# Softplus for the step sizes: the final sums move from GpSimd instructions to accumulating DMAs into the DRAM rows, with new semaphores for the stages

A Trainium2 kernel in raw Bass, reviewed for correctness before it was run.

## The reference

~~~python
import numpy as np
import jax
import jax.numpy as jnp
def _softmax(x, axis=-1):
    return jax.nn.softmax(x, axis=axis)
def _gelu(x):
    return jax.nn.gelu(x, approximate=True)
def _silu(x):
    return jax.nn.silu(x)
def _sigmoid(x):
    return jax.nn.sigmoid(x)
def _layernorm(x, axis=-1, eps=1e-05):
    m = jnp.mean(x, axis=axis, keepdims=True)
    v = jnp.var(x, axis=axis, keepdims=True)
    return (x - m) / jnp.sqrt(v + eps)
def _scatter_add(tgt, idx, src, axis=0):
    return tgt.at[idx].add(src)
def _segment_sum(src, seg, n):
    return jax.ops.segment_sum(src, seg, n)
kernel_name = 'mk_adaln_d1_jaxref_r2_789f65'
def setup_inputs(seed: int=0):
    np.random.seed(seed)
    _w = jnp.asarray
    def _L0_attn_setup():
        import jax, jax.numpy as jnp
        import numpy as np
        B, L = (2, 512)
        D_MODEL = 512
        D_STATE = 16
        K = 3
        EXPAND = 1
        D_INNER = D_MODEL * EXPAND
        def _silu(v):
            return v * jax.nn.sigmoid(v)
        def _mamba_fwd(x, W_in, conv_w, W_B, W_C, W_delta, delta_base, W_tau, A_log, W_out):
            residual = x
            z = x @ W_in
            val, gate = jnp.split(z, 2, axis=-1)
            v = jnp.transpose(val, (0, 2, 1))
            v = jax.lax.conv_general_dilated(v, conv_w, window_strides=(1,), padding=[((K - 1) // 2, (K - 1) // 2)], dimension_numbers=('NCH', 'OIH', 'NCH'), feature_group_count=D_INNER)
            val = jnp.transpose(_silu(v), (0, 2, 1))
            B_proj = val @ W_B
            C_proj = val @ W_C
            combined_delta = val @ W_delta + delta_base
            Delta = jax.nn.softplus(combined_delta @ W_tau)
            A = -jnp.exp(A_log)
            dA = Delta[..., None] * A
            A_bar = jnp.exp(dA)
            B_bar = jnp.expm1(dA) / (dA + 1e-06) * Delta[..., None] * B_proj[:, :, None, :]
            def step(h, inp):
                a_t, b_t, c_t, u_t = inp
                h = a_t * h + b_t * u_t[..., None]
                y_t = jnp.sum(h * c_t[:, None, :], axis=-1)
                return (h, y_t)
            h0 = jnp.zeros((x.shape[0], D_INNER, D_STATE), dtype=x.dtype)
            xs = (jnp.moveaxis(A_bar, 1, 0), jnp.moveaxis(B_bar, 1, 0), jnp.moveaxis(C_proj, 1, 0), jnp.moveaxis(val, 1, 0))
            _, ys = jax.lax.scan(step, h0, xs)
            y = jnp.moveaxis(ys, 0, 1)
            out = y * _silu(gate) @ W_out + residual
            return out
        key = jax.random.key(seed)
        ks = jax.random.split(key, 10)
        s = 0.02
        x = jax.random.normal(ks[0], (B, L, D_MODEL), dtype=jnp.float32)
        W_in = jax.random.normal(ks[1], (D_MODEL, 2 * D_INNER), dtype=jnp.float32) * s
        conv_w = jax.random.normal(ks[2], (D_INNER, 1, K), dtype=jnp.float32) * s
        W_B = jax.random.normal(ks[3], (D_INNER, D_STATE), dtype=jnp.float32) * s
        W_C = jax.random.normal(ks[4], (D_INNER, D_STATE), dtype=jnp.float32) * s
        W_delta = jax.random.normal(ks[5], (D_INNER, D_MODEL), dtype=jnp.float32) * s
        delta_base = jax.random.normal(ks[6], (D_MODEL,), dtype=jnp.float32)
        W_tau = jax.random.normal(ks[7], (D_MODEL, D_MODEL), dtype=jnp.float32) * s
        A_log = jnp.tile(jnp.log(jnp.arange(1, D_STATE + 1, dtype=jnp.float32)), (D_MODEL, 1))
        W_out = jax.random.normal(ks[8], (D_INNER, D_MODEL), dtype=jnp.float32) * s
        return {'x': x, 'W_in': W_in, 'conv_w': conv_w, 'W_B': W_B, 'W_C': W_C, 'W_delta': W_delta, 'delta_base': delta_base, 'W_tau': W_tau, 'A_log': A_log, 'W_out': W_out}
    _L0_attn_in = _L0_attn_setup()
    def _L0_ffn_setup():
        import jax, jax.numpy as jnp
        import numpy as np
        B, S, D, E, H, K = (4, 1024, 512, 8, 256, 2)
        key = jax.random.key(seed)
        ks = jax.random.split(key, 11)
        sc = 0.02
        return {'x': jax.random.normal(ks[0], (B, S, D), dtype=jnp.float32), 'gate_W': jax.random.normal(ks[1], (D, E), dtype=jnp.float32) * sc, 'W1': jax.random.normal(ks[2], (E, D, H), dtype=jnp.float32) * sc, 'b1': jnp.zeros((E, H), dtype=jnp.float32), 'W2': jax.random.normal(ks[3], (E, H, D), dtype=jnp.float32) * sc, 'b2': jnp.zeros((E, D), dtype=jnp.float32), 'Ws1': jax.random.normal(ks[4], (D, H), dtype=jnp.float32) * sc, 'bs1': jnp.zeros((H,), dtype=jnp.float32), 'Ws2': jax.random.normal(ks[5], (H, D), dtype=jnp.float32) * sc, 'bs2': jnp.zeros((D,), dtype=jnp.float32), 'route_scale': jnp.ones((), dtype=jnp.float32)}
    _L0_ffn_in = _L0_ffn_setup()
    _L0_c = _w((lambda *s: np.random.randn(*s).astype(np.float32) * 0.05)(4, 512))
    _L0_wmod = _w((lambda *s: np.random.randn(*s).astype(np.float32) * 0.05)(512, 6 * 512) * 512 ** (-0.5))
    _d = {'L0_attn_x': _L0_attn_in['x'], 'L0_attn_W_in': _L0_attn_in['W_in'], 'L0_attn_conv_w': _L0_attn_in['conv_w'], 'L0_attn_W_B': _L0_attn_in['W_B'], 'L0_attn_W_C': _L0_attn_in['W_C'], 'L0_attn_W_delta': _L0_attn_in['W_delta'], 'L0_attn_delta_base': _L0_attn_in['delta_base'], 'L0_attn_W_tau': _L0_attn_in['W_tau'], 'L0_attn_A_log': _L0_attn_in['A_log'], 'L0_attn_W_out': _L0_attn_in['W_out'], 'L0_ffn_gate_W': _L0_ffn_in['gate_W'], 'L0_ffn_W1': _L0_ffn_in['W1'], 'L0_ffn_b1': _L0_ffn_in['b1'], 'L0_ffn_W2': _L0_ffn_in['W2'], 'L0_ffn_b2': _L0_ffn_in['b2'], 'L0_ffn_Ws1': _L0_ffn_in['Ws1'], 'L0_ffn_bs1': _L0_ffn_in['bs1'], 'L0_ffn_Ws2': _L0_ffn_in['Ws2'], 'L0_ffn_bs2': _L0_ffn_in['bs2'], 'L0_ffn_route_scale': _L0_ffn_in['route_scale'], 'L0_c': _L0_c, 'L0_wmod': _L0_wmod}
    _x0 = _d['L0_attn_x']
    _d['L0_attn_x'] = jax.random.normal(jax.random.fold_in(jax.random.key(seed), 1), (4, 2048, 512), dtype=_x0.dtype)
    del _x0
    return _d
def reference(L0_attn_x, L0_attn_W_in, L0_attn_conv_w, L0_attn_W_B, L0_attn_W_C, L0_attn_W_delta, L0_attn_delta_base, L0_attn_W_tau, L0_attn_A_log, L0_attn_W_out, L0_ffn_gate_W, L0_ffn_W1, L0_ffn_b1, L0_ffn_W2, L0_ffn_b2, L0_ffn_Ws1, L0_ffn_bs1, L0_ffn_Ws2, L0_ffn_bs2, L0_ffn_route_scale, L0_c, L0_wmod):
    def _L0_attn_ref(x, W_in, conv_w, W_B, W_C, W_delta, delta_base, W_tau, A_log, W_out):
        import jax, jax.numpy as jnp
        import numpy as np
        B, L = (2, 512)
        D_MODEL = 512
        D_STATE = 16
        K = 3
        EXPAND = 1
        D_INNER = D_MODEL * EXPAND
        def _silu(v):
            return v * jax.nn.sigmoid(v)
        def _mamba_fwd(x, W_in, conv_w, W_B, W_C, W_delta, delta_base, W_tau, A_log, W_out):
            residual = x
            z = x @ W_in
            val, gate = jnp.split(z, 2, axis=-1)
            v = jnp.transpose(val, (0, 2, 1))
            v = jax.lax.conv_general_dilated(v, conv_w, window_strides=(1,), padding=[((K - 1) // 2, (K - 1) // 2)], dimension_numbers=('NCH', 'OIH', 'NCH'), feature_group_count=D_INNER)
            val = jnp.transpose(_silu(v), (0, 2, 1))
            B_proj = val @ W_B
            C_proj = val @ W_C
            combined_delta = val @ W_delta + delta_base
            Delta = jax.nn.softplus(combined_delta @ W_tau)
            A = -jnp.exp(A_log)
            dA = Delta[..., None] * A
            A_bar = jnp.exp(dA)
            B_bar = jnp.expm1(dA) / (dA + 1e-06) * Delta[..., None] * B_proj[:, :, None, :]
            def step(h, inp):
                a_t, b_t, c_t, u_t = inp
                h = a_t * h + b_t * u_t[..., None]
                y_t = jnp.sum(h * c_t[:, None, :], axis=-1)
                return (h, y_t)
            h0 = jnp.zeros((x.shape[0], D_INNER, D_STATE), dtype=x.dtype)
            xs = (jnp.moveaxis(A_bar, 1, 0), jnp.moveaxis(B_bar, 1, 0), jnp.moveaxis(C_proj, 1, 0), jnp.moveaxis(val, 1, 0))
            _, ys = jax.lax.scan(step, h0, xs)
            y = jnp.moveaxis(ys, 0, 1)
            out = y * _silu(gate) @ W_out + residual
            return out
        return _mamba_fwd(x, W_in, conv_w, W_B, W_C, W_delta, delta_base, W_tau, A_log, W_out)
    def _L0_ffn_ref(x, gate_W, W1, b1, W2, b2, Ws1, bs1, Ws2, bs2, route_scale):
        import jax, jax.numpy as jnp
        import numpy as np
        B, S, D, E, H, K = (4, 1024, 512, 8, 256, 2)
        scores = jax.nn.sigmoid(x @ gate_W) * route_scale
        topk_scores, topk_idx = jax.lax.top_k(scores, K)
        topk_w = topk_scores / topk_scores.sum(-1, keepdims=True)
        onehot = jax.nn.one_hot(topk_idx, E, dtype=x.dtype)
        gate_full = jnp.einsum('bsk,bske->bse', topk_w, onehot)
        h = jax.nn.gelu(jnp.einsum('bsd,edh->bseh', x, W1) + b1, approximate=False)
        y = jnp.einsum('bseh,ehd->bsed', h, W2) + b2
        expert_out = jnp.einsum('bse,bsed->bsd', gate_full, y)
        shared = jax.nn.gelu(x @ Ws1 + bs1, approximate=False) @ Ws2 + bs2
        return expert_out + shared
    x = L0_attn_x
    mod = (_silu(L0_c) @ L0_wmod).reshape(L0_c.shape[0], 6, 1, -1)
    sa, ca, ga, sb, cb, gb = (mod[:, 0], mod[:, 1], mod[:, 2], mod[:, 3], mod[:, 4], mod[:, 5])
    ga = (2 * (ga >= 0) - 1) * jnp.maximum(jnp.abs(ga), 0.25)
    gb = (2 * (gb >= 0) - 1) * jnp.maximum(jnp.abs(gb), 0.25)
    h = _layernorm(x, axis=-1) * (1 + ca) + sa
    x = x + ga * _L0_attn_ref(h, L0_attn_W_in, L0_attn_conv_w, L0_attn_W_B, L0_attn_W_C, L0_attn_W_delta, L0_attn_delta_base, L0_attn_W_tau, L0_attn_A_log, L0_attn_W_out)
    h = _layernorm(x, axis=-1) * (1 + cb) + sb
    x = x + gb * _L0_ffn_ref(h, L0_ffn_gate_W, L0_ffn_W1, L0_ffn_b1, L0_ffn_W2, L0_ffn_b2, L0_ffn_Ws1, L0_ffn_bs1, L0_ffn_Ws2, L0_ffn_bs2, L0_ffn_route_scale)
    return x
_drawn_inputs = setup_inputs
def setup_inputs(seed=0):
    import zlib
    import numpy as np
    out = dict(_drawn_inputs(seed))
    spreads = {'L0_ffn_b1': (0.0, 2.0),
     'L0_ffn_b2': (0.0, 2.0),
     'L0_ffn_bs1': (0.0, 2.0),
     'L0_ffn_bs2': (0.0, 1.872)}
    factors = {'L0_attn_W_in': 8.0,
     'L0_attn_conv_w': 8.0,
     'L0_attn_W_B': 8.0,
     'L0_attn_W_C': 8.0,
     'L0_attn_delta_base': 8.0,
     'L0_attn_W_tau': 8.0,
     'L0_attn_A_log': 8.0,
     'L0_attn_W_out': 8.0,
     'L0_ffn_gate_W': 2.915,
     'L0_ffn_W1': 4.164,
     'L0_ffn_W2': 3.9,
     'L0_ffn_Ws1': 2.956,
     'L0_ffn_Ws2': 2.762}
    for name, (base, spread) in spreads.items():
        noise = np.random.default_rng([zlib.crc32(name.encode()), seed]).standard_normal(out[name].shape)
        drawn = base * np.exp(spread * noise) if base else spread * noise
        out[name] = jnp.asarray(drawn.astype(out[name].dtype))
    for name, factor in factors.items():
        out[name] = (out[name] * factor).astype(out[name].dtype)
    return out
~~~

## The kernel before

This version passed the check below.

Parts that the change does not touch are left out, as marked.

~~~python
from contextlib import ExitStack
import numpy as np
import concourse.bass as bass
from concourse import mybir
ALU = mybir.AluOpType
ACT = mybir.ActivationFunctionType
F32 = mybir.dt.float32
BF16 = mybir.dt.bfloat16
AX_X = mybir.AxisListType.X
P = 128
BANK = 512
LN_EPS = 1e-5
DA_EPS = float(np.float32(1e-6))
DELTA_HI = 1e18
INV_GUARD = 1e-18
NO_SCORE = 3e38
Y_CAP = 1e9
def adaln_mamba_moe(nc, x, W_val, W_gate, taps, W_BC, W_deltaT, delta_base, W_tau, A_log, W_out, gate_W, W1, b1, W2, b2,
                    route_scale, cT, wmod, ident, onehot, out):
    NB, L, D = x.shape
    G = D // P
    N = A_log.shape[1]
    T = BANK
    TPB = T // P
    TB = 2 * T
    NQ = NB * L // T
    NK = NQ // 2
    NU = NK * G
    NC = NU * N
    QPB = L // T
    E = gate_W.shape[1]
    EX = E + 1
    HID = W1.shape[3]
    HT = HID // P
    MODS = wmod.shape[1] // D
    M_SA, M_CA, M_GA, M_SB, M_CB, M_GB = range(6)
    WIN = 2 * N
    BROW = 64
    AW = 3 * G
    AWB = 3
    HB = 6
    EXPERTS = (E,) + tuple(range(E))
    GROUPS = ((0, 1, 2), (3, 4, 5), (6, 7, 8))
    x_flat = x.rearrange("b l d -> (b l) d")
    out_flat = out.rearrange("b l d -> (b l) d")
    def dram(name, shape, dt=F32):
        return nc.dram_tensor(name, shape, dt).ap()
# ... lines 48 to 53 left out
    b_d = dram("b_parts", [NK, 3, N, TB], BF16)
    delta_d = dram("delta_rows", [NK, G, P, TB])
    u_d = dram("u_rows", [NK, G, P, TB])
    gate_d = dram("gate_rows", [NK, G, P, TB])
# ... lines 58 to 60 left out
    with ExitStack() as ctx:
        ctx.enter_context(nc.allow_non_contiguous_dma(reason="tables and slices of blocks"))
        def sb(name, shape, dt=F32):
            return ctx.enter_context(nc.sbuf_tensor(name, shape, dt))
        def sem(name):
            return ctx.enter_context(nc.semaphore(name))
# ... lines 67 to 69 left out
        ps = ctx.enter_context(nc.psum_tensor("ps", [P, 8, BANK], F32))
        JOB_BANK, JOB_BANKS, X_BANK = 0, 4, 4
# ... lines 72 to 134 left out
        wout = w1r[:].rearrange("p e k h -> p (e k h)").rearrange("p (k d) -> p k d", k=G)
        pre, lnw, tt1 = hTv, xa[:], uu[:]
        hidf = hid[:].rearrange("p s h t -> p (s h t)")
        stage = [x1[:], hf[:], hidf[:, 0:4 * T].rearrange("p (g t) -> p g t", g=4),
# ... lines 139 to 160 left out
        NH = 2 * NQ
# ... lines 162 to 171 left out
        LOADS = 9
        with nc.Block() as block:
# ... lines 174 to 260 left out
            def _(dve):
# ... lines 262 to 273 left out
                dve.wait_ge(halo_v, 3)
                v.tensor_scalar(hx[0:NH, :], hx[0:NH, :], hmom[:, 0:1], hspread[:, 1:2], ALU.subtract,
                                ALU.mult).then_inc(halo_v, 1)
                dve.wait_ge(mod_mm, 1)
                for m, add in enumerate((0.0, 1.0, 0.0, 0.0, 1.0, 0.0)):
                    done(v.tensor_scalar(mrow[0:NB, m, :], ps[0:NB, m, :], add, None, ALU.add))
                dve.wait_ge(setup_v, 6)
                for i, m in enumerate((M_GA, M_GB)):
# ... lines 282 to 284 left out
                for i in range(2):
                    done(v.tensor_scalar(signs[0:NB, i, :], signs[0:NB, i, :], -1.0, None, ALU.add))
                    done(v.tensor_scalar(mags[0:NB, i, :], mags[0:NB, i, :], 0.25, None, ALU.max))
                dve.wait_ge(setup_v, 14)
# ... lines 289 to 309 left out
                n = 4
                for step_, (m, op) in enumerate(((M_CA, ALU.mult), (M_SA, ALU.add))):
                    if step_:
                        dve.wait_ge(halo_v, n)
# ... lines 314 to 321 left out
                v.memset(halo[:, :, 0:NQ:QPB], 0.0)
                v.memset(halo[:, :, NQ + QPB - 1:NH:QPB], 0.0).then_inc(halo_v, 1)
                dve.wait_ge(base_mm, 1)
                done(v.tensor_copy(tau_bias[:], ps[:, 5, 0:G]))
                assert n + 1 == 5 + 4 * G
                dve.wait_ge(halo_val, 1)
                dve.wait_ge(ld, 16 * LOADS)
                for side in range(2):
                    done(v.tensor_tensor(vhalo[:, :, side * NQ:(side + 1) * NQ],
                                         ps[:, 6, 0:G * NH].rearrange("p (g i) -> p g i", g=G)[:, :, side * NQ:(side + 1) * NQ],
                                         tapc[:, 2 * side, :].unsqueeze(2).broadcast_to([P, G, NQ]), ALU.mult))
                dve.wait_ge(setup_v, count[0])
        u_ld = [sem("unit_loaded_0"), sem("unit_loaded_1")]
        C_ld = [sem("C_loaded_0"), sem("C_loaded_1")]
        B_ld = [sem("B_loaded_0"), sem("B_loaded_1")]
        nr_ln, nr_exp, nr_product, nr_minus, nrd_done = (
            sem("nrd_ln"), sem("nrd_exp"), sem("nrd_product"), sem("nrd_minus"), sem("nrd_done"))
        us_ld = [sem("u_loaded_0"), sem("u_loaded_1")]
        gate_ld, gy_st = sem("gate_loaded"), sem("gated_y_stored")
        sq_done, ln_done, inv_done, th_done, abar_done = (
            sem("square_done"), sem("ln_done"), sem("inverse_done"), sem("tanh_done"), sem("abar_done"))
        thinv_done, hC_done = sem("tanh_times_inverse_done"), sem("hC_done")
        B_ready, uB_done, p1_done, pw_done, bu_done, scan_done = (
            sem("B_ready"), sem("uB_done"), sem("abar_plus_1_done"), sem("weighted_done"), sem("bu_done"), sem("scan_done"))
        y_summed, y_gated, carry_done = sem("y_summed"), sem("y_gated"), sem("carry_done")
        a_stat, a_sqrt, a_rstd, a_shift, a_xn = (
            sem("a_stats"), sem("a_sqrt"), sem("a_rstd"), sem("a_shift"), sem("a_normalized"))
        tap_left, conv_done, b_split = sem("tap_left"), sem("conv_done"), sem("b_split")
        ax_ld = [sem("a_x_loaded_0"), sem("a_x_loaded_1")]
        aw_ld = [sem(f"a_weight_{i}_loaded") for i in range(AWB)]
        mm_t, mm_gate, mm_val, mm_p, mm_bc = sem("mm_t"), sem("mm_gate"), sem("mm_val"), sem("mm_p"), sem("mm_bc")
        ev_t, ev_gate, ev_val, ev_p, ev_bc = sem("ev_t"), sem("ev_gate"), sem("ev_val"), sem("ev_p"), sem("ev_bc")
        silu_u, silu_g = sem("silu_u"), sem("silu_gate")
        a_abs, a_exp, a_relu, a_t, a_corr, a_ln, a_log1p, delta_done = (
            sem("a_abs"), sem("a_exp"), sem("a_relu"), sem("a_rounded"), sem("a_correction"), sem("a_ln"), sem("a_log1p"),
            sem("delta_done"))
        st_gate, st_c, st_b, st_h, st_delta, st_u = (
            sem("gate_stored"), sem("c_stored"), sem("b_stored"), sem("h_stored"), sem("delta_stored"), sem("u_stored"))
        h_ld, gy_ld, wo_ld, b2_ld, g_st = (
            sem("h_loaded"), sem("gated_y_loaded"), sem("w_out_loaded"), sem("b2_loaded"), sem("gates_stored"))
        x1_ld, out_st = [sem(f"x1_tile_{i}_loaded") for i in range(TPB)], [sem(f"out_tile_{i}_stored") for i in range(TPB)]
        gb_ld = [sem("gate_rows_loaded_0"), sem("gate_rows_loaded_1")]
        w1_ld = [sem("w1_loaded_0"), sem("w1_loaded_1")]
        w2_ld = [sem(f"w2_loaded_{i}") for i in range(3)]
        mm_out, mm_t2, mm_log, mm_gT, mm_w1, mm_w2 = (
            sem("mm_out"), sem("mm_t2"), sem("mm_log"), sem("mm_gT"), sem("mm_w1"), sem("mm_w2"))
        ev_out, ev_t2, ev_log, ev_gT, ev_w1, ev_w2 = (
            sem("ev_out"), sem("ev_t2"), sem("ev_log"), sem("ev_gT"), sem("ev_w1"), sem("ev_w2"))
        f_dga, f_stat, f_sqrt, f_rstd, f_shift, f_xn, f_top, f_gates, gelu_done, gated_hid = (
            sem("f_diagonal"), sem("f_stats"), sem("f_sqrt"), sem("f_rstd"), sem("f_shift"), sem("f_normalized"), sem("f_top_steps"),
            sem("f_gates"), sem("gelu_done"), sem("gated_hidden"))
        NF = 6
        NS = len(stage)
        fold_ld, fold_st = [sem(f"fold_loaded_{i}") for i in range(NS)], [sem(f"fold_stored_{i}") for i in range(NS)]
        fold_rows, fold_done, fold_b2, fold_b2st = sem("fold_rows"), sem("fold_done"), sem("fold_b2"), sem("fold_b2_stored")
        def fold_src(i):
            b, j = divmod(i, NF)
            if j == 0:
                return W_out, woutg_d[b], G
            lo, hi = 2 * (j - 1), min(2 * j, EX)
            return (W2[lo:hi].rearrange("e p h d -> p e h d"), w2g_d[b, lo:hi].rearrange("e p h d -> p e h d"), HT * (hi - lo))
        def has(q):
            return 0 <= q < NQ
        def aw_consumed(i):
            q, j = divmod(i, AW)
            return (mm_val, mm_gate, mm_p)[j // G], G * q + j % G + 1
        def carries(c):
            u = unit(c)
            kept = L // TB - 1
            whole, part = divmod(u // G, L // TB)
            return whole * kept * G * N + part * G * N + c % (G * N) + 1
        def sums(c):
            return (N - 1) * (c // N) + c % N
# ... lines 395 to 398 left out
        WINDOWS = range(-3, NQ + 3)
        def sync_slot(sp, H, r):
# ... lines 401 to 414 left out
                    src = wdt_d[j - 2 * G]
                sp.dma_start(aw[:, i % AWB, :], src).then_inc(aw_ld[i % AWB], 16)
            def load_w1(q, p):
                if not has(q):
                    return
                i = EX * q + p
                ge(sp, mm_w1, 2 * (i - 1))
                if p < 2:
                    sp.wait_ge(mm_out, TPB * (q + 1))
                sp.dma_start(w1r[:, i % 2], W1[EXPERTS[p]]).then_inc(w1_ld[i % 2], 16)
            def load_w2(q, grp):
                if not has(q):
                    return
                ge(sp, mm_w2, 12 * q + 4 * grp)
                for p in GROUPS[grp]:
                    sp.dma_start(w2r[:, p % 3], w2g_d[q // QPB, EXPERTS[p]]).then_inc(w2_ld[p % 3], 16)
            def load_gate_row(q, e):
                if not has(q):
                    return
                if e < 2:
                    sp.wait_ge(g_st, 16 * (q + 1))
                ge(sp, gated_hid, 8 * q + e - 1)
                sp.dma_start(gbc[:, e % 2, :], g_d[q, e, :].partition_broadcast(P)).then_inc(gb_ld[e % 2], 16)
            def store_half(dst, q, g0, g1, src):
                return sp.dma_start(dst[q // 2, g0:g1, :, (q % 2) * T:(q % 2 + 1) * T].rearrange("g p t -> p g t"), src)
            if 0 <= c + 1 < NC:
                k, n = (c + 1) // (G * N), (c + 1) % N
                ge(sp, hC_done, c)
                if (c + 1) % (G * N) == 0:
                    sp.wait_ge(st_c, 16 * (2 * k + 2))
                sp.dma_start(Cb[:, (c + 1) % 2, :], c_d[k, n, :].partition_broadcast(P)).then_inc(C_ld[(c + 1) % 2], 16)
            def load_unit(u):
                k, g = divmod(u, G)
                if g == 0:
                    sp.wait_ge(st_delta, 64 * k + 48)
                if g == 2:
                    sp.wait_ge(st_delta, 64 * (k + 1))
                ge(sp, abar_done, N * (u - 1))
                sp.dma_start(delta[:, u % 2, :], delta_d[k, g]).then_inc(u_ld[u % 2], 16)
            if r in (1, 17) and 0 <= c // N + 1 < NU and (c // N + 1) % G:
                load_unit(c // N + 1)
            if r in (8, 24) and 0 <= c // N + 1 < NU:
                u = c // N + 1
                if u % G == 0:
                    sp.wait_ge(st_u, 32 * (u // G + 1))
                ge(sp, uB_done, N * (u - 1))
                sp.dma_start(us[:, u % 2, :], u_d[u // G, u % G]).then_inc(us_ld[u % 2], 16)
            if r == 24 and H % 2 and 0 <= (H + 1) // 2 < NK:
                k = (H + 1) // 2
                sp.wait_ge(st_b, 16 * (2 * k + 2))
                ge(sp, B_ready, G * N * (k - 1))
                lo = BROW * (k % 2)
                sp.dma_start(Brow[lo:lo + 3 * N, :], b_d[k].rearrange("j n t -> (j n) t")).then_inc(B_ld[k % 2], 16)
            if r in (2, 18) and 0 <= c // N - 1 < NU:
                u = c // N - 1
                sp.wait_ge(y_gated, u + 1)
                sp.dma_start(gy_d[u // G, u % G], gy[:]).then_inc(gy_st, 16)
            if r in (10, 26) and 0 <= c // N < NU:
                u = c // N
                ge(sp, gy_st, 16 * u)
                if u + 1 < NU:
                    sp.wait_ge(nr_minus, u + 2)
                    sp.wait_ge(nrd_done, u + 2)
                if u % G == 0:
                    sp.wait_ge(st_gate, 16 * (2 * (u // G) + 2))
                sp.dma_start(gy[:], gate_d[u // G, u % G]).then_inc(gate_ld, 16)
            if r == 31:
                load_aw(qn, 3)
            if r == 0:
                load_aw(qa, 4)
# ... lines 485 to 508 left out
            if r == 7:
                load_aw(qa, 7)
                load_aw(qa, 8)
                load_w1(qf, 0)
                load_w1(qf, 1)
            if r == 8:
                load_aw(qa, 9)
                load_aw(qa, 10)
            if r == 9:
                load_aw(qa, 11)
            if r == 10:
                if has(qa):
                    sp.wait_ge(silu_g, qa + 1)
                    store_half(gate_d, qa, 0, G, xa[:]).then_inc(st_gate, 16)
            half = slice((qa % 2) * T, (qa % 2 + 1) * T)
            if r == 11:
                load_aw(qn, 0)
                load_aw(qn, 1)
                load_aw(qn, 2)
            if r == 13:
                if has(qa):
                    sp.wait_ge(ev_bc, qa + 1)
                    sp.dma_start(c_d[qa // 2, :, half], bct[N:2 * N, :]).then_inc(st_c, 16)
            if r == 14 and has(qa):
                sp.wait_ge(b_split, 5 * (qa + 1))
                sp.dma_start(b_d[qa // 2, :, :, half].rearrange("j n t -> n j t"), b_parts).then_inc(st_b, 16)
            if r in (14, 15, 16, 17, 18, 19):
                load_w1(qf, r - 12)
            if r == 16 and has(qf):
                sp.wait_ge(ev_gT, qf + 1)
                sp.dma_start(g_d[qf], gT).then_inc(g_st, 16)
                load_gate_row(qf, 0)
                load_gate_row(qf, 1)
            if r in (18, 21) and has(qa):
                gp = r // 21
                sp.wait_ge(delta_done, 2 * qa + gp + 1)
                store_half(delta_d, qa, 2 * gp, 2 * gp + 2, pre[:, 2 * gp:2 * gp + 2, :]).then_inc(st_delta, 16)
            if r in (18, 19, 22, 23, 24):
                load_gate_row(qf, {18: 2, 19: 3, 22: 4, 23: 5, 24: 6}[r])
            if r == 19 and H % 2 and 0 <= (H + 1) // 2 < NK:
                load_unit(G * ((H + 1) // 2))
            if r in (19, 21) and has(qn):
                part = r // 21
                ge(sp, delta_done, 2 * qn - 1 + part)
                lo = qn * T + part * 2 * P
                sp.dma_start(xa[:, 2 * part:2 * part + 2, :],
                             x_flat[lo:lo + 2 * P, :].rearrange("(t p) d -> p t d", p=P)).then_inc(ax_ld[part], 16)
            if r == 23:
                load_w2(qf, 1)
            if r == 24:
                load_w1(qf, 8)
            if r == 28:
                if has(qx):
                    ge(sp, mm_w1, 2 * EX * qx)
                    if qx == 0:
                        for i in range(NS):
                            n_st = len(range(i, NF * NB, NS))
                            sp.wait_ge(fold_st[i], 16 * n_st)
                        sp.wait_ge(fold_b2st, 16 * NB)
                    sp.dma_start(wout, woutg_d[qx // QPB]).then_inc(wo_ld, 16)
                    sp.wait_ge(st_h, 16 * (qx + 1))
                    sp.dma_start(hf[:], h_d[qx]).then_inc(h_ld, 16)
            if r == 30:
                load_gate_row(qf, 7)
                load_w2(qf, 2)
            if r == 31:
                if has(qn):
                    sp.wait_ge(ev_t, G * (qn + 1))
                    sp.dma_start(h_d[qn], hTv).then_inc(st_h, 16)
            f = c + 8
            if 0 <= f < 2 * NF * NB + 4:
                if f % 2 == 0 and f // 2 < NF * NB:
                    i = f // 2
                    if i % NF == 0:
                        b = i // NF
                        ge(sp, fold_done, i)
                        ge(sp, fold_b2, b)
# ... lines 586 to 600 left out
        def act_window(act, H, w):
# ... lines 602 to 607 left out
                if c % N == 0:
                    act.wait_ge(nrd_done, u + 1)
                ge(act, pw_done, c - 5)
                s.activation(inv[:, c % 6, :], nrd[:, u % 2, :], ACT.Square, bias=1.0,
                             scale=kappa[:, c % N, u % G:u % G + 1]).then_inc(sq_done, 1)
            def log(c):
                act.wait_ge(sq_done, c + 1)
                s.activation(inv[:, c % 6, :], inv[:, c % 6, :], ACT.Ln, bias=consts[:, 1:2]).then_inc(ln_done, 1)
            def exps(c):
                u = unit(c)
                act.wait_ge(ln_done, c + 1)
                s.activation(inv[:, c % 6, :], inv[:, c % 6, :], ACT.Exp, scale=-1.0).then_inc(inv_done, 1)
                ge(act, thinv_done, c - 1)
                s.activation(th[:, c % 2, :], delta[:, u % 2, :], ACT.Tanh,
                             scale=halfA[:, c % N, u % G:u % G + 1]).then_inc(th_done, 1)
                ge(act, scan_done, c - 3)
                s.activation(abar[:, c % 4, :], delta[:, u % 2, :], ACT.Exp,
                             scale=negA[:, c % N, u % G:u % G + 1]).then_inc(abar_done, 1)
            def take_t(q, gs):
                if has(q):
                    ge(act, st_delta, 32 * q)
                    for g in gs:
                        act.wait_ge(mm_t, G * q + g + 1)
                        s.activation(hTv[:, g, :], ps[:, bank_of["t", q, g], :], ACT.Identity,
                                     bias=col(q // QPB, M_SA, g), scale=col(q // QPB, M_CA, g)).then_inc(ev_t, 1)
            def take_gate(q, ms):
                if has(q):
                    for m in ms:
                        act.wait_ge(mm_gate, G * q + m + 1)
                        s.activation(xa[:, m, :], ps[:, bank_of["gate", q, m], :], ACT.Identity).then_inc(ev_gate, 1)
            def take_val(q, ms):
                if has(q):
                    ge(act, st_u, 16 * q)
                    ge(act, a_log1p, 2 * q)
                    for m in ms:
                        act.wait_ge(mm_val, G * q + m + 1)
                        o, middle = ps[:, bank_of["val", q, m], :], tapc[:, 1, m:m + 1]
                        s.activation(uu[:, m, 1:T - 1], o[:, 1:T - 1], ACT.Identity, scale=middle).then_inc(ev_val, 1)
                        s.activation(uu[:, m, 0:1], o[:, 0:1], ACT.Identity, scale=middle,
                                     bias=vhalo[:, m, q:q + 1]).then_inc(ev_val, 1)
                        s.activation(uu[:, m, T - 1:T], o[:, T - 1:T], ACT.Identity, scale=middle,
                                     bias=vhalo[:, m, NQ + q:NQ + q + 1]).then_inc(ev_val, 1)
            def silu_of_u(q):
                if has(q):
                    act.wait_ge(conv_done, G * (q + 1))
                    s.activation(uu[:], uu[:], ACT.Silu).then_inc(silu_u, 1)
            def silu_of_gate(q):
                if has(q):
                    act.wait_ge(ev_gate, G * (q + 1))
                    s.activation(xa[:], xa[:], ACT.Silu).then_inc(silu_g, 1)
            def softplus_exp(q, gp):
                if has(q):
                    part = slice(2 * gp, 2 * gp + 2)
                    act.wait_ge(ev_p, G * q + 2 * gp + 2)
                    act.wait_ge(st_gate, 16 * (q + 1))
                    s.activation(lnw[:, part, :], pre[:, part, :], ACT.Abs).then_inc(a_abs, 1)
                    act.wait_ge(a_abs, 2 * q + gp + 1)
                    s.activation(lnw[:, part, :], lnw[:, part, :], ACT.Exp, scale=-1.0).then_inc(a_exp, 1)
                    s.activation(pre[:, part, :], pre[:, part, :], ACT.Relu).then_inc(a_relu, 1)
            def softplus_ln(q, gp):
                if has(q):
                    part = slice(2 * gp, 2 * gp + 2)
                    act.wait_ge(a_corr, 2 * q + gp + 1)
                    s.activation(lnw[:, part, :], lnw[:, part, :], ACT.Ln, bias=1.0).then_inc(a_ln, 1)
            def take_t2(q, gs):
                if has(q):
                    for g in gs:
# ... lines 675 to 964 left out
        def dve_slot(dve, H, r):
# ... lines 966 to 976 left out
            def times_abar(c):
                if 0 <= c < NC:
                    dve.wait_ge(abar_done, c + 1)
                    dve.wait_ge(uB_done, c + 1)
                    v.scalar_tensor_tensor(X(c), abar[:, c % 4, :], 1.0, X(c), ALU.add, ALU.mult).then_inc(p1_done, 1)
            def times_weight(c):
                if 0 <= c < NC:
# ... lines 984 to 988 left out
            def times_ratio(c):
                if 0 <= c < NC:
                    u = unit(c)
                    dve.wait_ge(pw_done, c + 1)
                    v.scalar_tensor_tensor(X(c), nrd[:, u % 2, :], inv_kappa[:, c % N, u % G:u % G + 1], X(c), ALU.add,
                                           ALU.mult).then_inc(bu_done, 1)
            def scan(c):
                if 0 <= c < NC:
# ... lines 997 to 1004 left out
                    v.tensor_tensor_scan(hs[:, c % 3, :], abar[:, c % 4, :], X(c),
                                         0.0 if first else carry[:, u % G, c % N:c % N + 1], ALU.mult, ALU.add).then_inc(scan_done, 1)
            def tile_stats(src, st, sm, tts):
                for tt in tts:
# ... lines 1009 to 1016 left out
            def add_x1(kind, q, i, done, taken_):
                if has(q):
                    dve.wait_ge(done, i + 1)
                    j = i - (4 if kind == "out" else 12) * q
                    v.tensor_tensor(x1[:, j % TPB, :], ps[:, bank_of[kind, q, j], :], x1[:, j % TPB, :], ALU.add).then_inc(taken_, 1)
            def rounded(q, gp):
                if has(q):
                    part = slice(2 * gp, 2 * gp + 2)
                    dve.wait_ge(a_exp, 2 * q + gp + 1)
                    dve.wait_ge(st_u, 16 * (q + 1))
                    dve.wait_ge(mm_bc, q + 1)
                    v.tensor_scalar(tt1[:, part, :], lnw[:, part, :], 1.0, -1.0, ALU.add, ALU.add).then_inc(a_t, 1)
            def take_p(q, g):
                if has(q):
                    dve.wait_ge(st_h, 16 * (q + 1))
                    dve.wait_ge(mm_p, G * q + g + 1)
                    v.tensor_scalar(pre[:, g, :], ps[:, bank_of["p", q, g], :], tau_bias[:, g:g + 1], DELTA_HI, ALU.add,
                                    ALU.min).then_inc(ev_p, 1)
            def convolve(q, m):
                if has(q):
# ... lines 1037 to 1039 left out
                    v.scalar_tensor_tensor(uu[:, m, 1:T], o[:, 0:T - 1], tapc[:, 0, m:m + 1], uu[:, m, 1:T], ALU.mult,
                                           ALU.add).then_inc(tap_left, 1)
                    dve.wait_ge(tap_left, i)
                    v.scalar_tensor_tensor(uu[:, m, 0:T - 1], o[:, 1:T], tapc[:, 2, m:m + 1], uu[:, m, 0:T - 1], ALU.mult,
                                           ALU.add).then_inc(conv_done, 1)
            def split_b(q):
                if has(q):
# ... lines 1047 to 1054 left out
                    for j in range(3):
                        step(v.tensor_copy(b_parts[:, j, :], o))
                        if j < 2:
                            step(v.tensor_tensor(o, o, b_parts[:, j, :], ALU.subtract))
            def top_two(q):
                n = [0]
# ... lines 1061 to 1069 left out
                for tt in range(TPB):
                    step(v.max(best[:, tt, :], sco[:, tt, :]), tt == TPB - 1)
                step(v.tensor_reduce(chosen[:, :, 0:2], best[:, :, 0:2].unsqueeze(3), AX_X, ALU.add))
                for tt in range(TPB):
                    step(v.match_replace(rest[:, tt, :], chosen[:, tt, :], sco[:, tt, :], 0.0), tt == TPB - 1)
                step(v.scalar_tensor_tensor(score, score, rs_sb[:, 0:1], rest[:], ALU.mult, ALU.subtract))
                step(v.tensor_reduce(gsum[:], score, AX_X, ALU.add))
                step(v.reciprocal(gsum[:], gsum[:]))
                assert n[0] == 13
# ... lines 1079 to 1149 left out
        def pool_slot(pool, H, r):
            gp_ = nc.gpsimd
            c = WIN * H + r
            qa, qn, qf, qp = H + 2, H + 3, H - 2, H - 3
            def times_C(c):
                if 0 <= c < NC:
                    u = unit(c)
                    pool.wait_ge(scan_done, c + 1)
                    pool.wait_ge(C_ld[c % 2], 16 * (c // 2 + 1))
                    if (u // G) % (L // TB) + 1 < L // TB:
                        gp_.tensor_copy(carry[:, u % G, c % N:c % N + 1], hs[:, c % 3, TB - 1:TB]).then_inc(carry_done, 1)
                        pool.wait_ge(carry_done, carries(c))
                    if c % N == 0:
                        ge(pool, y_gated, u)
                    gp_.tensor_tensor(hs[:, c % 3, :] if c % N else ysum[:], hs[:, c % 3, :], Cb[:, c % 2, :],
                                      ALU.mult).then_inc(hC_done, 1)
            def add_to_y(c):
                if 0 <= c < NC and c % N:
                    pool.wait_ge(hC_done, c + 1)
                    if c % N > 1:
                        pool.wait_ge(y_summed, 16 * sums(c - 1))
                    gp_.dma_start(ysum[:], hs[:, c % 3, :], accum_op=ALU.add).then_inc(y_summed, 16)
            def gate_y(u):
                if 0 <= u < NU:
                    pool.wait_ge(y_summed, 16 * (N - 1) * (u + 1))
                    pool.wait_ge(gate_ld, 16 * (u + 1))
                    gp_.tensor_tensor(gy[:], ysum[:], gy[:], ALU.mult).then_inc(y_gated, 1)
            def weight(c):
                if 0 <= c < NC:
                    u = unit(c)
                    pool.wait_ge(inv_done, c + 1)
                    pool.wait_ge(th_done, c + 1)
                    gp_.tensor_tensor(inv[:, c % 6, :], inv[:, c % 6, :], th[:, c % 2, :], ALU.mult).then_inc(thinv_done, 1)
            def shift_of(rstd, mom, sm, i):
                gp_.tensor_tensor(rstd[:, :, 1], mom[:, :, 0], rstd[:, :, 0], ALU.mult).then_inc(sm, 1)
                pool.wait_ge(sm, 2 * i + 1)
                gp_.tensor_scalar(rstd[:, :, 1], rstd[:, :, 1], -1.0, 0.0, ALU.mult, ALU.add).then_inc(sm, 1)
            def normalize(dst, src, rstd, done):
                for tt in range(TPB):
                    ins = gp_.tensor_scalar(dst[:, tt, :], src[:, tt, :], rstd[:, tt, 0:1], rstd[:, tt, 1:2], ALU.mult, ALU.add)
                ins.then_inc(done, 1)
            def gating(q, p):
                if has(q):
                    e = EXPERTS[p]
                    pool.wait_ge(gelu_done, EX * q + p + 1)
                    pool.wait_ge(gb_ld[e % 2], 16 * (4 * q + e // 2 + 1))
                    gp_.tensor_tensor(hidden(p), hidden(p), gbc[:, e % 2, :].unsqueeze(1).broadcast_to([P, HT, T]),
                                      ALU.mult).then_inc(gated_hid, 1)
            def correction(q, gp):
                if has(q):
                    part = slice(2 * gp, 2 * gp + 2)
                    pool.wait_ge(a_t, 2 * q + gp + 1)
                    gp_.tensor_tensor(tt1[:, part, :], tt1[:, part, :], lnw[:, part, :], ALU.subtract).then_inc(a_corr, 1)
            def log1p(q, gp):
                if has(q):
                    part = slice(2 * gp, 2 * gp + 2)
                    pool.wait_ge(a_ln, 2 * q + gp + 1)
                    gp_.tensor_tensor(lnw[:, part, :], lnw[:, part, :], tt1[:, part, :], ALU.subtract).then_inc(a_log1p, 1)
            def softplus(q, gp):
                if has(q):
                    part = slice(2 * gp, 2 * gp + 2)
                    pool.wait_ge(a_relu, 2 * q + gp + 1)
                    pool.wait_ge(a_log1p, 2 * q + gp + 1)
                    gp_.tensor_tensor(pre[:, part, :], pre[:, part, :], lnw[:, part, :], ALU.add).then_inc(delta_done, 1)
            def newton(u, place):
                if 0 <= u < NU:
                    if place == 0:
                        pool.wait_ge(nr_exp, u + 1)
                        ge(pool, gy_st, 16 * (u - 1))
                        gp_.tensor_tensor(gy[:], delta[:, u % 2, :], nrd[:, u % 2, :], ALU.mult).then_inc(nr_product, 1)
                    if place == 1:
                        pool.wait_ge(nr_product, u + 1)
                        gp_.tensor_scalar(gy[:], gy[:], 1.0, -2.0, ALU.mult, ALU.add).then_inc(nr_minus, 1)
                    if place == 2:
                        pool.wait_ge(nr_minus, u + 1)
                        gp_.tensor_tensor(nrd[:, u % 2, :], nrd[:, u % 2, :], gy[:], ALU.mult).then_inc(nrd_done, 1)
            if r in (1, 17):
                gate_y(c // N - 1)
            times_C(c - 1)
            if r in (7, 8, 9):
                newton(c // N + 1, r - 7)
            if r in (25, 26, 27):
                newton(c // N + 1, r - 25)
            if r == 10 and has(qf):
                pool.wait_ge(f_rstd, qf + 1)
                shift_of(rstdF, momF, f_shift, qf)
                pool.wait_ge(f_shift, 2 * qf + 2)
                normalize(xn, x1, rstdF, f_xn)
            if r in (14, 15):
                correction(qa, r - 14)
            if r == 16:
                log1p(qa, 0)
            if r == 17:
                softplus(qa, 0)
            if r == 20:
                softplus(qa, 1)
            if r in (18, 19):
                gating(qf, r - 17)
            if r == 19:
                log1p(qa, 1)
            if r in (22, 23, 24):
                gating(qf, r - 19)
            if r in (29, 30):
                gating(qf, r - 23)
            if r == 31:
                gating(qf, 8)
            weight(c + 2)
            add_to_y(c - 1)
            f = c + 6
            if 0 <= f < 2 * NF * NB:
                i, part = divmod(f, 2)
                _, _, w = fold_src(i)
                lo, hi = 2 * part, min(2 * part + 2, w)
                if part == 0:
                    pool.wait_ge(fold_ld[i % NS], 16 * (i // NS + 1))
                    if i % NF == 0:
                        pool.wait_ge(fold_rows, 32 * (i // NF + 1))
                        ge(pool, fold_b2st, 16 * (i // NF))
                        gp_.tensor_tensor(fold_b2g, b2g[:], gbc[0:EX, 1, :], ALU.mult).then_inc(fold_b2, 1)
                if lo < hi:
                    row = gbc[:, 0 if i % NF == 0 else 1, :].unsqueeze(1).broadcast_to([P, hi - lo, T])
                    ins = gp_.tensor_tensor(stage[i % NS][:, lo:hi, :], stage[i % NS][:, lo:hi, :], row, ALU.mult)
                    if hi == w:
                        ins.then_inc(fold_done, 1)
        with nc.Block() as block:
            @block.sync
            def _(sp):
                for H in WINDOWS:
                    for r in range(WIN):
                        sync_slot(sp, H, r)
                for tt in range(TPB):
                    sp.wait_ge(out_st[tt], 16 * NQ)
            @block.scalar
            def _(act):
                for H in WINDOWS:
                    for w in range(WIN // 4):
                        act_window(act, H, w)
            @block.tensor
            def _(pe):
                for H in WINDOWS:
                    for r in range(WIN):
                        pe_slot(pe, H, r)
# ... lines 1292 to 1296 left out
            @block.gpsimd
            def _(pool):
                for H in WINDOWS:
                    for r in range(WIN):
                        pool_slot(pool, H, r)
def kernel(**inputs):
    import numpy as _np
# ... lines 1304 to 1307 left out
    NB, L, D = a["L0_attn_x"].shape
    E, _, H = a["L0_ffn_W1"].shape
    G = D // 128
# ... lines 1311 to 1316 left out
    laid = {
# ... lines 1318 to 1336 left out
        "onehot": _np.tile(_np.eye(a["L0_attn_A_log"].shape[1], dtype=_np.float32), (3, 1)).astype(
# ... lines 1338 to 1341 left out
    for name, arr in laid.items():
        arr = c(arr)
        arrays[f"in_{name}"] = arr
        args.append(nc.dram_tensor(f"in_{name}", arr.shape, _mybir.dt.from_np(arr.dtype), kind="ExternalInput").ap())
    args.append(nc.dram_tensor("out_0", a["L0_attn_x"].shape, _mybir.dt.float32, kind="ExternalOutput").ap())
# ... lines 1347 to 1350 left out
~~~

## The change

The step size is softplus, built as relu plus the log of one plus exp(-|x|) plus a rounding correction. The two GpSimd additions per half-block that assembled it are removed. SP stores the relu part to `delta_d` as soon as it exists, and GpSimd then issues two accumulating DMAs that add the correction and the log onto the same rows. This frees GpSimd time, and the readers of the rows and the buffers that are used again wait on the new completion semaphores.

~~~diff
--- before.py
+++ after.py
@@ -351,11 +351,11 @@
         aw_ld = [sem(f"a_weight_{i}_loaded") for i in range(AWB)]
         mm_t, mm_gate, mm_val, mm_p, mm_bc = sem("mm_t"), sem("mm_gate"), sem("mm_val"), sem("mm_p"), sem("mm_bc")
         ev_t, ev_gate, ev_val, ev_p, ev_bc = sem("ev_t"), sem("ev_gate"), sem("ev_val"), sem("ev_p"), sem("ev_bc")
         silu_u, silu_g = sem("silu_u"), sem("silu_gate")
-        a_abs, a_exp, a_relu, a_t, a_corr, a_ln, a_log1p, delta_done = (
-            sem("a_abs"), sem("a_exp"), sem("a_relu"), sem("a_rounded"), sem("a_correction"), sem("a_ln"), sem("a_log1p"),
-            sem("delta_done"))
+        a_abs, a_exp, a_relu, a_t, a_corr, a_ln = (
+            sem("a_abs"), sem("a_exp"), sem("a_relu"), sem("a_rounded"), sem("a_correction"), sem("a_ln"))
+        st_corr, st_ln = sem("correction_added"), [sem("log_added_0"), sem("log_added_1")]
         st_gate, st_c, st_b, st_h, st_delta, st_u = (
             sem("gate_stored"), sem("c_stored"), sem("b_stored"), sem("h_stored"), sem("delta_stored"), sem("u_stored"))
         h_ld, gy_ld, wo_ld, b2_ld, g_st = (
             sem("h_loaded"), sem("gated_y_loaded"), sem("w_out_loaded"), sem("b2_loaded"), sem("gates_stored"))
@@ -444,12 +444,10 @@
                     sp.wait_ge(st_c, 16 * (2 * k + 2))
                 sp.dma_start(Cb[:, (c + 1) % 2, :], c_d[k, n, :].partition_broadcast(P)).then_inc(C_ld[(c + 1) % 2], 16)
             def load_unit(u):
                 k, g = divmod(u, G)
-                if g == 0:
-                    sp.wait_ge(st_delta, 64 * k + 48)
-                if g == 2:
-                    sp.wait_ge(st_delta, 64 * (k + 1))
+                if g % 2 == 0:
+                    sp.wait_ge(st_ln[g // 2], 32 * (k + 1))
                 ge(sp, abar_done, N * (u - 1))
                 sp.dma_start(delta[:, u % 2, :], delta_d[k, g]).then_inc(u_ld[u % 2], 16)
             if r in (1, 17) and 0 <= c // N + 1 < NU and (c // N + 1) % G:
                 load_unit(c // N + 1)
@@ -538,19 +536,19 @@
                 sp.wait_ge(ev_gT, qf + 1)
                 sp.dma_start(g_d[qf], gT).then_inc(g_st, 16)
                 load_gate_row(qf, 0)
                 load_gate_row(qf, 1)
-            if r in (18, 21) and has(qa):
-                gp = r // 21
-                sp.wait_ge(delta_done, 2 * qa + gp + 1)
+            if r in (14, 15) and has(qa):
+                gp = r - 14
+                sp.wait_ge(a_relu, 2 * qa + gp + 1)
                 store_half(delta_d, qa, 2 * gp, 2 * gp + 2, pre[:, 2 * gp:2 * gp + 2, :]).then_inc(st_delta, 16)
             if r in (18, 19, 22, 23, 24):
                 load_gate_row(qf, {18: 2, 19: 3, 22: 4, 23: 5, 24: 6}[r])
             if r == 19 and H % 2 and 0 <= (H + 1) // 2 < NK:
                 load_unit(G * ((H + 1) // 2))
             if r in (19, 21) and has(qn):
                 part = r // 21
-                ge(sp, delta_done, 2 * qn - 1 + part)
+                ge(sp, st_ln[part], 16 * qn)
                 lo = qn * T + part * 2 * P
                 sp.dma_start(xa[:, 2 * part:2 * part + 2, :],
                              x_flat[lo:lo + 2 * P, :].rearrange("(t p) d -> p t d", p=P)).then_inc(ax_ld[part], 16)
             if r == 23:
@@ -637,9 +635,9 @@
                         s.activation(xa[:, m, :], ps[:, bank_of["gate", q, m], :], ACT.Identity).then_inc(ev_gate, 1)
             def take_val(q, ms):
                 if has(q):
                     ge(act, st_u, 16 * q)
-                    ge(act, a_log1p, 2 * q)
+                    ge(act, st_corr, 32 * q)
                     for m in ms:
                         act.wait_ge(mm_val, G * q + m + 1)
                         o, middle = ps[:, bank_of["val", q, m], :], tapc[:, 1, m:m + 1]
                         s.activation(uu[:, m, 1:T - 1], o[:, 1:T - 1], ACT.Identity, scale=middle).then_inc(ev_val, 1)
@@ -1198,20 +1196,21 @@
             def correction(q, gp):
                 if has(q):
                     part = slice(2 * gp, 2 * gp + 2)
                     pool.wait_ge(a_t, 2 * q + gp + 1)
-                    gp_.tensor_tensor(tt1[:, part, :], tt1[:, part, :], lnw[:, part, :], ALU.subtract).then_inc(a_corr, 1)
-            def log1p(q, gp):
-                if has(q):
-                    part = slice(2 * gp, 2 * gp + 2)
+                    gp_.tensor_tensor(tt1[:, part, :], lnw[:, part, :], tt1[:, part, :], ALU.subtract).then_inc(a_corr, 1)
+            def delta_rows(q, gp):
+                return delta_d[q // 2, 2 * gp:2 * gp + 2, :, (q % 2) * T:(q % 2 + 1) * T].rearrange("g p t -> p g t")
+            def add_correction(q, gp):
+                if has(q):
+                    pool.wait_ge(a_corr, 2 * q + gp + 1)
+                    pool.wait_ge(st_delta, 16 * (2 * q + gp + 1))
+                    gp_.dma_start(delta_rows(q, gp), tt1[:, 2 * gp:2 * gp + 2, :], accum_op=ALU.add).then_inc(st_corr, 16)
+            def add_log(q, gp):
+                if has(q):
                     pool.wait_ge(a_ln, 2 * q + gp + 1)
-                    gp_.tensor_tensor(lnw[:, part, :], lnw[:, part, :], tt1[:, part, :], ALU.subtract).then_inc(a_log1p, 1)
-            def softplus(q, gp):
-                if has(q):
-                    part = slice(2 * gp, 2 * gp + 2)
-                    pool.wait_ge(a_relu, 2 * q + gp + 1)
-                    pool.wait_ge(a_log1p, 2 * q + gp + 1)
-                    gp_.tensor_tensor(pre[:, part, :], pre[:, part, :], lnw[:, part, :], ALU.add).then_inc(delta_done, 1)
+                    pool.wait_ge(st_corr, 16 * (2 * q + gp + 1))
+                    gp_.dma_start(delta_rows(q, gp), lnw[:, 2 * gp:2 * gp + 2, :], accum_op=ALU.add).then_inc(st_ln[gp], 16)
             def newton(u, place):
                 if 0 <= u < NU:
                     if place == 0:
                         pool.wait_ge(nr_exp, u + 1)
@@ -1236,26 +1235,24 @@
                 pool.wait_ge(f_shift, 2 * qf + 2)
                 normalize(xn, x1, rstdF, f_xn)
             if r in (14, 15):
                 correction(qa, r - 14)
-            if r == 16:
-                log1p(qa, 0)
-            if r == 17:
-                softplus(qa, 0)
-            if r == 20:
-                softplus(qa, 1)
             if r in (18, 19):
                 gating(qf, r - 17)
-            if r == 19:
-                log1p(qa, 1)
             if r in (22, 23, 24):
                 gating(qf, r - 19)
             if r in (29, 30):
                 gating(qf, r - 23)
             if r == 31:
                 gating(qf, 8)
             weight(c + 2)
             add_to_y(c - 1)
+            if r in (15, 16):
+                add_correction(qa, r - 15)
+            if r == 17:
+                add_log(qa, 0)
+            if r == 20:
+                add_log(qa, 1)
             f = c + 6
             if 0 <= f < 2 * NF * NB:
                 i, part = divmod(f, 2)
                 _, _, w = fold_src(i)
~~~

## The check

The check is the build for the chip, then a run in the instruction-level simulator with its race detector on. The run must end, and the outputs must be finite and agree with the reference within bounds. The ways it can end:

A. it passes
B. a data race: two accesses to the same memory (SBUF, PSUM or DRAM) that nothing orders, a PSUM bank conflict among them
C. a semaphore race: a wait that different increments can meet, or an increment or clear that is not ordered with a wait and can change what the wait sees
D. deadlock or hang: instructions wait on each other for ever, whether the build finds the cycle, the simulator stops, or the run times out
E. NaN or inf turns up in an output or on the way
F. wrong values: finite, but they differ from the reference by more than the check allows
G. a read of memory that was never written or still holds another tile's data, or an access out of bounds
H. the build refuses the kernel: no space, an operand or instruction that the hardware rules do not allow, or a check of the builder such as low-precision accumulation
I. the chip stops the program with an error

## The review, before the run

**Chain for one half-block (q, gp).** SP stores relu to `delta_d` (`st_delta` += 16). GpSimd adds `tt1` (`st_corr` += 16), then adds `lnw` (`st_ln[gp]` += 16). All three touch the same DRAM bytes, so each step must see the one before it complete.

**Least trusted: `st_delta` and `st_corr`, shared by both halves.**
- SP issues the store for gp=0 at r=14 and for gp=1 at r=15. At H=-2 it waits between them only on `a_relu` >= 2q+2. ACT produces that from `ev_p`, `st_gate` and `a_abs`, so nothing there depends on the first store landing.
- GpSimd at r=15 runs `pool.wait_ge(st_delta, 16 * (2 * q + gp + 1))`. For q=0, gp=0 that is 16, while both stores may be in flight and the total can reach 32.
- By the Trainium skill's DMA page, a DMA posts its 16 as separate per-engine completions, and DMAs from one issuer do not complete in FIFO order. Nine increments from gp=0 and seven from gp=1 meet the wait, and the accumulate may start on rows whose relu has not landed.
- `st_corr` repeats the pattern. `add_correction(q, 0)` goes out at r=15 and `add_correction(q, 1)` at r=16, with no `st_corr` wait between them.
- `add_log(q, 0)` at r=17 waits for 16(2q+1), which a mix of both corrections can meet. Two read-modify-writes of the same rows could then overlap.
- GpSimd's `y_summed` waits in between count other DMAs. At H=-2 there are none of them.
- The gp=1 waits, 16(2q+2), need every increment and are sound.
- The old code avoided this. Its stores sat at r=18 and r=21, and the 64k+48 wait ran on SP at r=19, before the fourth store was issued. Elsewhere in-flight slots have their own semaphores (`ax_ld`, `aw_ld`, `w2_ld`, `x1_ld`). The first exposure is qa=0, at H=-2.

**Checked and safe.**
- `st_ln` is split by half. `load_unit` waits 32(k+1), which is q=2k and q=2k+1. Block q+1 cannot increment early, because its x load first waits `ge(sp, st_ln[part], 16 * qn)`.
- `xa` (`lnw`) is overwritten by that x load, on matching slices, only after `add_log` finished reading.
- `uu` (`tt1`) is next written by `take_val`, behind `ge(act, st_corr, 32 * q)`, the full count of earlier blocks.
- `pre` (`hTv`) is next written by `take_t`, behind `st_delta` 32q, also a full count.
- The in-place Ln waits `a_corr`, so `correction` has read `lnw` first. `add_correction` waits `a_corr` before its DMA reads `tt1`.
- Deadlock: SP at r=14 and r=15 now waits for relu. GpSimd at those slots already waited for the exp and rounding just upstream, and the needed C rows, gate store and weights go out earlier. At r=19 and r=21 SP waits for GpSimd r=17 and r=20, which need nothing later from SP in the visible code.
- Shapes: `delta_rows` is [P, 2, T] like its source. All operands are fp32 and the accumulate is issued from GpSimd, as the hardware requires.
- Numerics: `correction` is now e - t, so relu + (e - t) + ln(1 + t) is the same sum. For very negative x it gives 0 + e + 0. Where relu is large, the lost bits are below its last place.
- The visible uses of `a_log1p` and `delta_done` are all replaced.

The ambiguous waits also leave the DRAM accesses unordered, so a data-race report is the main alternative failure. A pass would need the detector to treat DMAs on one queue as completing in order.

A 0.12, B 0.09, C 0.72, D 0.03, E 0.005, F 0.015, G 0.005, H 0.01, I 0.005.

Forecast: C

## The result

The version failed with a semaphore race.

~~~text
SemaphoreRace: Pool (I-28891) waits for semaphore $192 delta_stored >= 16, which can be met by SP (I-344) (incremented it to 16) and also by SP (I-346) (incremented it to 32): on hardware the wait may pass after either.
~~~

## The repair

A later version passed the same check. Against the failing version:

~~~diff
--- before.py
+++ after.py
@@ -348,21 +348,22 @@
             sem("a_stats"), sem("a_sqrt"), sem("a_rstd"), sem("a_shift"), sem("a_normalized"))
         tap_left, conv_done, b_split = sem("tap_left"), sem("conv_done"), sem("b_split")
         ax_ld = [sem("a_x_loaded_0"), sem("a_x_loaded_1")]
         aw_ld = [sem(f"a_weight_{i}_loaded") for i in range(AWB)]
         mm_t, mm_gate, mm_val, mm_p, mm_bc = sem("mm_t"), sem("mm_gate"), sem("mm_val"), sem("mm_p"), sem("mm_bc")
         ev_t, ev_gate, ev_val, ev_p, ev_bc = sem("ev_t"), sem("ev_gate"), sem("ev_val"), sem("ev_p"), sem("ev_bc")
         silu_u, silu_g = sem("silu_u"), sem("silu_gate")
         a_abs, a_exp, a_relu, a_t, a_corr, a_ln = (
             sem("a_abs"), sem("a_exp"), sem("a_relu"), sem("a_rounded"), sem("a_correction"), sem("a_ln"))
-        st_corr, st_ln = sem("correction_added"), [sem("log_added_0"), sem("log_added_1")]
-        st_gate, st_c, st_b, st_h, st_delta, st_u = (
-            sem("gate_stored"), sem("c_stored"), sem("b_stored"), sem("h_stored"), sem("delta_stored"), sem("u_stored"))
+        st_delta, st_corr = [sem("relu_stored_0"), sem("relu_stored_1")], [sem("correction_added_0"), sem("correction_added_1")]
+        st_ln = [sem("log_added_0"), sem("log_added_1")]
+        st_gate, st_c, st_b, st_h, st_u = (
+            sem("gate_stored"), sem("c_stored"), sem("b_stored"), sem("h_stored"), sem("u_stored"))
         h_ld, gy_ld, wo_ld, b2_ld, g_st = (
             sem("h_loaded"), sem("gated_y_loaded"), sem("w_out_loaded"), sem("b2_loaded"), sem("gates_stored"))
         x1_ld, out_st = [sem(f"x1_tile_{i}_loaded") for i in range(TPB)], [sem(f"out_tile_{i}_stored") for i in range(TPB)]
         gb_ld = [sem("gate_rows_loaded_0"), sem("gate_rows_loaded_1")]
         w1_ld = [sem("w1_loaded_0"), sem("w1_loaded_1")]
         w2_ld = [sem(f"w2_loaded_{i}") for i in range(3)]
         mm_out, mm_t2, mm_log, mm_gT, mm_w1, mm_w2 = (
             sem("mm_out"), sem("mm_t2"), sem("mm_log"), sem("mm_gT"), sem("mm_w1"), sem("mm_w2"))
         ev_out, ev_t2, ev_log, ev_gT, ev_w1, ev_w2 = (
@@ -534,19 +535,19 @@
                 load_w1(qf, r - 12)
             if r == 16 and has(qf):
                 sp.wait_ge(ev_gT, qf + 1)
                 sp.dma_start(g_d[qf], gT).then_inc(g_st, 16)
                 load_gate_row(qf, 0)
                 load_gate_row(qf, 1)
             if r in (14, 15) and has(qa):
                 gp = r - 14
                 sp.wait_ge(a_relu, 2 * qa + gp + 1)
-                store_half(delta_d, qa, 2 * gp, 2 * gp + 2, pre[:, 2 * gp:2 * gp + 2, :]).then_inc(st_delta, 16)
+                store_half(delta_d, qa, 2 * gp, 2 * gp + 2, pre[:, 2 * gp:2 * gp + 2, :]).then_inc(st_delta[gp], 16)
             if r in (18, 19, 22, 23, 24):
                 load_gate_row(qf, {18: 2, 19: 3, 22: 4, 23: 5, 24: 6}[r])
             if r == 19 and H % 2 and 0 <= (H + 1) // 2 < NK:
                 load_unit(G * ((H + 1) // 2))
             if r in (19, 21) and has(qn):
                 part = r // 21
                 ge(sp, st_ln[part], 16 * qn)
                 lo = qn * T + part * 2 * P
                 sp.dma_start(xa[:, 2 * part:2 * part + 2, :],
@@ -617,32 +618,34 @@
                 s.activation(inv[:, c % 6, :], inv[:, c % 6, :], ACT.Exp, scale=-1.0).then_inc(inv_done, 1)
                 ge(act, thinv_done, c - 1)
                 s.activation(th[:, c % 2, :], delta[:, u % 2, :], ACT.Tanh,
                              scale=halfA[:, c % N, u % G:u % G + 1]).then_inc(th_done, 1)
                 ge(act, scan_done, c - 3)
                 s.activation(abar[:, c % 4, :], delta[:, u % 2, :], ACT.Exp,
                              scale=negA[:, c % N, u % G:u % G + 1]).then_inc(abar_done, 1)
             def take_t(q, gs):
                 if has(q):
-                    ge(act, st_delta, 32 * q)
+                    ge(act, st_delta[0], 16 * q)
+                    ge(act, st_delta[1], 16 * q)
                     for g in gs:
                         act.wait_ge(mm_t, G * q + g + 1)
                         s.activation(hTv[:, g, :], ps[:, bank_of["t", q, g], :], ACT.Identity,
                                      bias=col(q // QPB, M_SA, g), scale=col(q // QPB, M_CA, g)).then_inc(ev_t, 1)
             def take_gate(q, ms):
                 if has(q):
                     for m in ms:
                         act.wait_ge(mm_gate, G * q + m + 1)
                         s.activation(xa[:, m, :], ps[:, bank_of["gate", q, m], :], ACT.Identity).then_inc(ev_gate, 1)
             def take_val(q, ms):
                 if has(q):
                     ge(act, st_u, 16 * q)
-                    ge(act, st_corr, 32 * q)
+                    ge(act, st_corr[0], 16 * q)
+                    ge(act, st_corr[1], 16 * q)
                     for m in ms:
                         act.wait_ge(mm_val, G * q + m + 1)
                         o, middle = ps[:, bank_of["val", q, m], :], tapc[:, 1, m:m + 1]
                         s.activation(uu[:, m, 1:T - 1], o[:, 1:T - 1], ACT.Identity, scale=middle).then_inc(ev_val, 1)
                         s.activation(uu[:, m, 0:1], o[:, 0:1], ACT.Identity, scale=middle,
                                      bias=vhalo[:, m, q:q + 1]).then_inc(ev_val, 1)
                         s.activation(uu[:, m, T - 1:T], o[:, T - 1:T], ACT.Identity, scale=middle,
                                      bias=vhalo[:, m, NQ + q:NQ + q + 1]).then_inc(ev_val, 1)
             def silu_of_u(q):
@@ -1197,24 +1200,24 @@
                 if has(q):
                     part = slice(2 * gp, 2 * gp + 2)
                     pool.wait_ge(a_t, 2 * q + gp + 1)
                     gp_.tensor_tensor(tt1[:, part, :], lnw[:, part, :], tt1[:, part, :], ALU.subtract).then_inc(a_corr, 1)
             def delta_rows(q, gp):
                 return delta_d[q // 2, 2 * gp:2 * gp + 2, :, (q % 2) * T:(q % 2 + 1) * T].rearrange("g p t -> p g t")
             def add_correction(q, gp):
                 if has(q):
                     pool.wait_ge(a_corr, 2 * q + gp + 1)
-                    pool.wait_ge(st_delta, 16 * (2 * q + gp + 1))
-                    gp_.dma_start(delta_rows(q, gp), tt1[:, 2 * gp:2 * gp + 2, :], accum_op=ALU.add).then_inc(st_corr, 16)
+                    pool.wait_ge(st_delta[gp], 16 * (q + 1))
+                    gp_.dma_start(delta_rows(q, gp), tt1[:, 2 * gp:2 * gp + 2, :], accum_op=ALU.add).then_inc(st_corr[gp], 16)
             def add_log(q, gp):
                 if has(q):
                     pool.wait_ge(a_ln, 2 * q + gp + 1)
-                    pool.wait_ge(st_corr, 16 * (2 * q + gp + 1))
+                    pool.wait_ge(st_corr[gp], 16 * (q + 1))
                     gp_.dma_start(delta_rows(q, gp), lnw[:, 2 * gp:2 * gp + 2, :], accum_op=ALU.add).then_inc(st_ln[gp], 16)
             def newton(u, place):
                 if 0 <= u < NU:
                     if place == 0:
                         pool.wait_ge(nr_exp, u + 1)
                         ge(pool, gy_st, 16 * (u - 1))
                         gp_.tensor_tensor(gy[:], delta[:, u % 2, :], nrd[:, u % 2, :], ALU.mult).then_inc(nr_product, 1)
                     if place == 1:
                         pool.wait_ge(nr_product, u + 1)
~~~

## Why

**The fault.** `delta_stored` (`st_delta`) counts the relu stores of both halves of a block, and one wait asks for only part of what can be in flight. SP issues the two stores at `if r in (14, 15) and has(qa):`, and each ends in `.then_inc(st_delta, 16)`. At H=-2 the only visible wait on SP between the two stores is `sp.wait_ge(a_relu, 2 * qa + gp + 1)`. That semaphore comes from ACT and says nothing about the first store having landed.

GpSimd runs `add_correction(qa, 0)` at r=15 with `pool.wait_ge(st_delta, 16 * (2 * q + gp + 1))`. This wait asks for 16 only when 2q + gp + 1 = 1, so the wait in the message is q=0, gp=0, at H=-2 because `qa` is H + 2. Only SP increments this semaphore, so its first two increments, to 16 and to 32, are the stores of q=0, gp=0 and q=0, gp=1. Nothing orders the second after GpSimd's wait. That is the message: `delta_stored >= 16` can be met by I-344 and also by I-346.

The count does not say which DMA it came from. Both sides of a store have the 128 partitions as their slowest dimension, so by the Trainium skill's page "DMA: Bandwidth & Descriptors" each store spreads over 16 engines and each engine adds 1. Nine from one store and seven from the other make 16 while neither is complete.

In the version before, the stores used the same semaphore but no visible wait was partial. At r=19 SP waited for 64k + 48. With H odd and qa = 2k + 1, SP had by then issued 2(2k + 1) + 1 = 4k + 3 stores, which is exactly 64k + 48. The change added a reader that needs one of two stores in flight.

**The repair.** `st_delta` becomes a pair indexed by half. The store increments `st_delta[gp]` and GpSimd waits `st_delta[gp], 16 * (q + 1)`. The next increment of that half is the store of block q+1. It comes after SP's `ge(sp, st_ln[part], 16 * qn)`, which needs `add_log(q, gp)` done and hence this wait passed. Each wait is therefore a full count of everything that can be in flight on its semaphore. This cures the fault and does not merely silence the check.

`st_corr` is split the same way. The two corrections leave GpSimd at r=15 and r=16, and `add_log(q, 0)` waited for 16(2q + 1) at r=17. At H=-2 nothing visible on GpSimd between r=16 and r=17 waits for a correction to land. The lines give the same partial count, but the one message printed is about `st_delta`. No run of a version with only `st_delta` split is shown.

The paired waits in `take_t` and `take_val` only follow the renaming. The old 32q waits were full counts.

**Not settled.** The run does not show a wrong value or a data race. It shows that the wait is ambiguous.

## On a chip

Yes: the accumulate could read `delta_d` rows whose relu had not yet landed, and either the addition or the relu would be lost, giving wrong step sizes. This rests on the skill's DMA page, which says that DMAs in flight on one semaphore can fill each other's count (stale data seen on trn2) and that a write landing inside an accumulate is lost; how often it would happen here is not shown.

## The review in hindsight

The review forecast C and named the reported wait. The deciding step was to set the wait's number against what could be in flight: "For q=0, gp=0 that is 16, while both stores may be in flight and the total can reach 32." It closed the way out by noting that what lies between the two stores on SP does not depend on the first one landing. It also separated the sound waits, "The gp=1 waits, 16(2q+2), need every increment", from the unsound ones.

It pointed at `st_corr` as the same pattern, and the repair split that too, though no run isolates it. Its numerics and deadlock checks agree with the repaired version, which kept that arithmetic and issue order and passed.

## What to carry to other kernels

When a change adds a wait on a DMA semaphore that already exists, count how many DMAs on it can be in flight at that wait. Where nothing orders those DMAs one after the other, the wait is sound only if it asks for the full total; a part of the total can be filled by another DMA's engine completions, even from the same issuer. Give each slot that can be in flight its own semaphore, as the repair did per half, and check that the next increment of that semaphore is ordered after the wait. One place where this matters is an accumulating DMA that follows a store to the same bytes.
